# A change to a kernel

A Trainium2 kernel in Tile for eight cores. Each change is traced through the code before it is run; then its result is given, and at the end why.

## The inputs

From the reference program:

~~~python
kernel_name = 'mk_prb_d1_jaxref_r4_b4c94a'
~~~

The reference program's inputs, by name, type and shape, before any split over the cores:

~~~text
L0_attn_x: bfloat16 [4, 2048, 256]
L0_attn_Wq: bfloat16 [256, 256]
L0_attn_bq: bfloat16 [256]
L0_attn_Wk: bfloat16 [256, 256]
L0_attn_bk: bfloat16 [256]
L0_attn_Wv: bfloat16 [256, 256]
L0_attn_bv: bfloat16 [256]
L0_attn_Wp: bfloat16 [256, 256]
L0_attn_bp: bfloat16 [256]
L0_attn_bias_table: bfloat16 [499, 16]
L0_attn_temperature: bfloat16 [1]
L0_ffn_w1: bfloat16 [1024, 256]
L0_ffn_b1: bfloat16 [1024]
L0_ffn_w2: bfloat16 [256, 1024]
L0_ffn_b2: bfloat16 [256]
~~~

## The kernel

This version passes the check below.

~~~python
import numpy as np
import ml_dtypes
import concourse.bass as bass
import concourse.tile as tile
from concourse import mybir
from contextlib import ExitStack
FP = mybir.dt.float32
BF = mybir.dt.bfloat16
ALU = mybir.AluOpType
ACTF = mybir.ActivationFunctionType
AX = mybir.AxisListType
ET = mybir.EngineType
NTOK = 2048
EMB = 256
NH = 16
NHG = 4
NT = 16
WLEN = 768
SLOTS = 3
HEAD_KT = 4
QK_BOUND = 40.0
BUSY = 0
GUARD_ENGINES = [ET.PE, ET.Activation, ET.DVE]
BIAS_BOUND = 20.0
QB = [(0, 512), (512, 256), (768, 128), (896, 128)]
KORD = [0, 1, 2, 3, 4, 5, 8, 9, 10, 11, 12, 13, 6, 7, 14, 15]
BIAS = {(6, 0): 1, (7, 0): 0, (7, 1): 1, (14, 0): 3, (15, 0): 2, (15, 1): 3}
def input_shard_spec():
    return {"L0_attn_x": (("core_a", "core_b"), None, None)}
def kernel(tc, ins, outs):
    nc = tc.nc
    out = outs[0]
    pid = nc.partition_id()
    half = pid % 2
    ident_np = np.eye(128, dtype=np.float32).astype(ml_dtypes.bfloat16)
    ident_d = nc.inline_tensor(ident_np, name="ident_c")
    flip_d = nc.inline_tensor(np.ascontiguousarray(ident_np[::-1]), name="flip_c")
    scr = nc.dram_tensor("bias_scr", [NH, WLEN], BF)
    scr2 = nc.dram_tensor("bias_scr2", [NH, 512], BF)
    with ExitStack() as st:
        con = st.enter_context(tc.sbuf_pool(name="con", bufs=1))
        wk = st.enter_context(tc.sbuf_pool(name="wk", bufs=2))
        pp = st.enter_context(tc.sbuf_pool(name="pp", bufs=5))
        w1p = st.enter_context(tc.sbuf_pool(name="w1p", bufs=1))
        dr = st.enter_context(tc.tile_pool(name="dr", bufs=1, space=bass.MemoryType.DRAM))
        ps_s = st.enter_context(tc.psum_pool(name="ps_s", bufs=2))
        ps_a = st.enter_context(tc.psum_pool(name="ps_a", bufs=1))
        ps_m = st.enter_context(tc.psum_pool(name="ps_m", bufs=1))
        st.enter_context(tc.manual_schedule(engines={ET.Activation, ET.PE, ET.DVE, ET.Pool}))
        nc.scalar.preload_act_table_set("natural_log_exp_and_others")
        xo = con.tile([128, NT, EMB], BF, name="xo")
        xv = ins["L0_attn_x"][0].rearrange("(i two p) c -> two p i c", two=2, p=128)
        own = xv[bass.ds(half, 1)].rearrange("o p i c -> (o p) i c")
        oth = xv[bass.ds(1 - half, 1)].rearrange("o p i c -> (o p) i c")
        nc.sync.dma_start(out=xo[:, 0:2], in_=own[:, 0:2])
        nc.sync.dma_start(out=xo[:, 2:4], in_=own[:, 2:4])
        wraw = {}
        def load_w(nm, eng):
            t = con.tile([128, 2, EMB], BF, name="raw" + nm)
            eng.dma_start(out=t[:], in_=ins["L0_attn_" + nm].rearrange("(k p) c -> p k c", p=128))
            wraw[nm] = t
        load_w("Wk", nc.scalar)
        load_w("Wq", nc.scalar)
        ident = con.tile([128, 128], BF, name="ident")
        nc.scalar.dma_start(out=ident[:], in_=ident_d[:, :])
        brow = con.tile([1, 3, NH, 32], BF, name="brow")
        nc.gpsimd.memset(brow[:], 0.0)
        nc.gpsimd.memset(brow[:, 1, :, 16:17], 1.0)
        tmp1 = con.tile([128, 1], BF, name="tmp1")
        with nc.allow_non_contiguous_dma(reason="padded bias rows"):
            nc.scalar.dma_start(out=tmp1[:], in_=ins["L0_attn_temperature"][:].partition_broadcast(128))
            for k, nm in enumerate(("bq", "bk", "bv")):
                nc.sync.dma_start(out=brow[:, k, :, 0:16], in_=ins["L0_attn_" + nm].rearrange("(o h d) -> o h d", o=1, d=16))
            nc.sync.dma_start(out=xo[:, 4:8], in_=own[:, 4:8])
            load_w("Wv", nc.sync)
        nc.sync.dma_start(out=xo[:, 8:12], in_=oth[:, 0:4])
        tab = con.tile([128, 4, NH], BF, name="tab")
        tv = ins["L0_attn_bias_table"]
        nc.sync.dma_start(out=xo[:, 12:16], in_=oth[:, 4:8])
        flip = con.tile([128, 128], BF, name="flip")
        wpad = {}
        for nm in ("Wk", "Wq"):
            t = con.tile([128, 2, NH, 32], BF, name="pad" + nm)
            nc.gpsimd.memset(t[:], 0.0)
            wpad[nm] = t
        epsb = con.tile([128, 1], FP, name="epsb")
        nc.vector.memset(epsb[:], 1e-5)
        one1 = con.tile([1, 1], BF, name="one1")
        nc.vector.memset(one1[:], 1.0)
        ones = con.tile([128, 128], BF, name="ones")
        nc.vector.memset(ones[:], 1.0 / 1024.0)
        wz = con.tile([128, 512], BF, name="wz")
        nc.vector.memset(wz[:], 0.0)
        vt = con.tile([128, NT, NH, 32], BF, name="vt")
        nc.gpsimd.memset(vt[:, 0:4, :, 16:32], 1.0)
        nc.gpsimd.memset(vt[:, 4:16, :, 16:32], 1.0)
        wp_pad = con.tile([128, NHG, EMB], BF, name="wp_pad")
        w1n = con.tile([128, 8, EMB], BF, name="w1n")
        w2n = con.tile([128, 2, 1024], BF, name="w2n")
        bpb = con.tile([128, EMB], BF, name="bpb")
        b2b = con.tile([128, EMB], BF, name="b2b")
        b1b = con.tile([128, 8], BF, name="b1b")
        sc = con.tile([128, 1], FP, name="sc")
        bqk = con.tile([128, 3, NHG], FP, name="bqk")
        bqs = con.tile([128, NHG], FP, name="bqs")
        bv_b = con.tile([128, NHG], BF, name="bv_b")
        whl = con.tile([NH, WLEN], BF, name="whl")
        nc.gpsimd.memset(wp_pad[:], 0.0)
        nc.gpsimd.memset(tab[:], 0.0)
        nc.gpsimd.memset(whl[:], 0.0)
        def later_loads():
            nc.sync.dma_start(out=tab[:, 0:3, :], in_=tv[0:384, :].rearrange("(k p) h -> p k h", p=128))
            nc.sync.dma_start(out=tab[0:115, 3, :], in_=tv[384:499, :])
            nc.sync.dma_start(out=flip[:], in_=flip_d[:, :])
            nc.sync.dma_start(out=blk[:], in_=blk_d[:, :])
            nc.sync.dma_start(out=w1n[:], in_=ins["L0_ffn_w1"].rearrange("(t p) c -> p t c", p=128))
            nc.sync.dma_start(out=w2n[:], in_=ins["L0_ffn_w2"].rearrange("(t p) c -> p t c", p=128))
            wpv = ins["L0_attn_Wp"].rearrange("(g j d) c -> j d g c", j=4, d=16)
            for j in range(4):
                nc.sync.dma_start(out=wp_pad[32 * j:32 * j + 16, :, :], in_=wpv[j])
            nc.sync.dma_start(out=bpb[:], in_=ins["L0_attn_bp"][:].partition_broadcast(128))
            nc.sync.dma_start(out=b2b[:], in_=ins["L0_ffn_b2"][:].partition_broadcast(128))
            with nc.allow_non_contiguous_dma(reason="tiny"):
                nc.sync.dma_start(out=b1b[:], in_=ins["L0_ffn_b1"].rearrange("(t p) -> p t", p=128))
        mv = con.tile([128, NT, 2], FP, name="mv")
        rstd = con.tile([128, NT], FP, name="rstd")
        xnT = con.tile([128, 2, NTOK], BF, name="xnT")
        kT = con.tile([128, NHG, NTOK], BF, name="kT")
        qT = con.tile([128, NHG, 1024], BF, name="qT")
        xns = {}
        def stats(i0, n):
            bs = [wk.tile([128, 6], FP, name="bs%d" % k) for k in range(n)]
            for k in range(n):
                nc.vector.bn_stats(bs[k][:], xo[:, i0 + k, :])
                if k:
                    nc.vector.bn_aggr(mv[:, i0 + k - 1, :], bs[k - 1][:])
            nc.vector.bn_aggr(mv[:, i0 + n - 1, :], bs[n - 1][:])
        def ln_rstd(i0, n):
            s = slice(i0, i0 + n)
            nc.scalar.activation(rstd[:, s], mv[:, s, 1], ACTF.Ln, bias=epsb[:])
            nc.scalar.activation(rstd[:, s], rstd[:, s], ACTF.Exp, scale=-0.5)
        def ln_apply(c, zs, eng):
            if c not in xns:
                xns[c] = wk.tile([128, 4, EMB], BF, name="xn")
            for z in zs:
                i = 4 * c + z
                eng.tensor_scalar(xns[c][:, z, :], xo[:, i, :], mv[:, i, 0:1], rstd[:, i:i + 1], op0=ALU.subtract, op1=ALU.mult)
        def transp(c, h):
            pt = ps_m.tile([128, 2, 256], BF, name="M")
            for z in range(2):
                for k in range(2):
                    nc.tensor.transpose(pt[:, k, 128 * z:128 * z + 128], xns[c][:, 2 * h + z, 128 * k:128 * k + 128], ident[:])
            a = 512 * c + 256 * h
            nc.vector.tensor_copy(xnT[:, :, a:a + 256], pt[:])
        def proj_mm(p, nm, g, cs):
            for k in range(2):
                nc.tensor.matmul(p, wpad[nm][:, k, 4 * g:4 * g + 4, :].rearrange("p h d -> p (h d)"), xnT[:, k, cs], start=(k == 0), stop=(k == 1))
        def proj_k(g, a, w):
            p = ps_m.tile([128, w], FP, name="M")
            proj_mm(p[:], "Wk", g, slice(a, a + w))
            nc.vector.tensor_scalar_add(kT[:, g, a:a + w], p[:], bqk[:, 1, g:g + 1])
        def proj_q(g, a, w):
            p = ps_m.tile([128, w], FP, name="M")
            proj_mm(p[:], "Wq", g, slice(a, a + w))
            nc.vector.tensor_scalar(qT[:, g, a:a + w], p[:], bqk[:, 0, g:g + 1], sc[:], op0=ALU.add, op1=ALU.mult)
        def proj_v(i, n=1):
            p = ps_m.tile([128, n, EMB], FP, name="M")
            for z in range(n):
                for k in range(2):
                    nc.tensor.matmul(p[:, z, :], xnT[:, k, 128 * (i + z):128 * (i + z) + 128], wraw["Wv"][:, k, :], start=(k == 0), stop=(k == 1))
            nc.vector.tensor_copy(vt[:, i:i + n, :, 0:16], p[:].rearrange("p z (h d) -> p z h d", d=16))
        biasT = con.tile([128, 4, NH, 128], BF, name="biasT")
        t498 = con.tile([NH, 1], FP, name="t498")
        def bias_prep():
            pb = ps_m.tile([NH, 512], BF, name="M")
            for k in range(4):
                nc.tensor.transpose(pb[:, 128 * k:128 * k + 128], tab[:, k, :], ident[:])
            nc.vector.tensor_copy(t498[:], pb[:, 498:499])
            nc.vector.tensor_scalar(whl[:, 0:499], pb[:, 0:499], t498[:], sc[0:NH, :], op0=ALU.subtract, op1=ALU.mult)
            nc.sync.dma_start(out=scr[:, :], in_=whl[:])
            nc.sync.dma_start(out=scr2[:, :], in_=whl[:, bass.ds(half * 256, 512)])
            sa, sb = scr[:, :], scr2[:, :]
            for blk in range(4):
                if blk < 2:
                    src = bass.AP(sa.tensor, 128 * (1 + 2 * blk), [[1, 128], [WLEN, NH], [1, 128]])
                else:
                    src = bass.AP(sb.tensor, 256 * (blk - 2), [[1, 128], [512, NH], [1, 128]])
                nc.sync.dma_start(out=biasT[:, blk], in_=src)
        alpha1 = con.tile([128, 8], FP, name="alpha1")
        b1 = con.tile([128, 8], FP, name="b1")
        w1T = con.tile([128, 2, 1024], BF, name="w1T")
        w2T = con.tile([128, 8, EMB], BF, name="w2T")
        al2 = con.tile([128, EMB], FP, name="al2")
        hT = con.tile([128, 8, 1024], BF, name="hT")
        base = con.tile([128, 8, EMB], FP, name="base")
        cb = con.tile([128, EMB], FP, name="cb")
        sg = w1p.tile([128, 8, EMB], BF, name="sg")
        sl = w1p.tile([128, 8, EMB], BF, name="sl")
        w2r = w1p.tile([128, 8, EMB], BF, name="w2r")
        bvr = con.tile([128, NHG, 128], BF, name="bvr")
        def f_alpha(z):
            nc.vector.tensor_reduce(alpha1[:, z:z + 1], w1n[:, z, :], axis=AX.X, op=ALU.add, apply_absolute_value=True)
            if z == 7:
                nc.vector.tensor_scalar_mul(alpha1[:], alpha1[:], 1.0 / EMB)
                nc.vector.tensor_copy(b1[:], b1b[:])
        def f_sign(dst, src, z):
            s = slice(2 * z, 2 * z + 2)
            nc.vector.tensor_scalar(sg[:, s, :], src[:, s, :], 0.0, None, op0=ALU.is_gt)
            nc.vector.tensor_scalar(sl[:, s, :], src[:, s, :], 0.0, None, op0=ALU.is_lt)
            nc.vector.tensor_sub(dst[:, s, :], sg[:, s, :], sl[:, s, :])
        def f_w1t(q):
            pt = ps_m.tile([128, 2, 256], BF, name="M")
            for k in range(2):
                for t in range(2):
                    nc.tensor.transpose(pt[:, k, 128 * t:128 * t + 128], sg[:, 2 * q + t, 128 * k:128 * k + 128], ident[:])
            nc.vector.tensor_copy(w1T[:, :, 256 * q:256 * q + 256], pt[:])
        def f_w2t(q):
            pt = ps_m.tile([128, 2, EMB], BF, name="M")
            for t in range(2):
                for d in range(2):
                    nc.tensor.transpose(pt[:, t, 128 * d:128 * d + 128], w2n[:, d, 128 * (2 * q + t):128 * (2 * q + t) + 128], ident[:])
            nc.vector.tensor_copy(w2r[:, 2 * q:2 * q + 2, :], pt[:])
        def f_abs(z):
            s = slice(2 * z, 2 * z + 2)
            nc.vector.tensor_mul(sg[:, s, :], w2T[:, s, :], w2r[:, s, :])
        part = {}
        down_done = set()
        def piece(key, n, z, shape, mm, done):
            if z == 0:
                part[key] = ps_m.tile(shape, FP, name="M")
            mm(part[key], z)
            if z == n - 1:
                done(part.pop(key))
        def f_al2(z):
            def mm(p, z):
                for t in (2 * z, 2 * z + 1):
                    nc.tensor.matmul(p[:], ones[:], sg[:, t, :], start=(t == 0), stop=(t == 7))
            piece("al2", 4, z, [128, EMB], mm, lambda p: nc.vector.tensor_copy(al2[:], p[:]))
        def f_cb(z):
            def mm(p, z):
                for g in (2 * z, 2 * z + 1):
                    nc.tensor.matmul(p[:], bvr[:, g, :], wp_pad[:, g, :], start=(g == 0), stop=(g == NHG - 1))
            def done(p):
                nc.vector.tensor_add(cb[:], p[:], bpb[:])
                nc.vector.tensor_add(cb[:], cb[:], b2b[:])
                for i in range(8):
                    nc.gpsimd.tensor_tensor(base[:, i, :], xo[:, i, :], cb[:], op=ALU.add)
            piece("cb", 2, z, [128, EMB], mm, done)
        def f_up(t, small=False):
            if small:
                ps = [pool.tile([128, 1, 512], FP, name=nm) for pool, nm in ((ps_m, "M"), (ps_a, "acc"))]
            else:
                p = ps_s.tile([128, 2, 512], FP, name="S")
                ps = [p[:, 0:1, :], p[:, 1:2, :]]
            for c in range(2):
                for k in range(2):
                    nc.tensor.matmul(ps[c][:, 0, :], w1T[:, k, 128 * t:128 * t + 128], xnT[:, k, 512 * c:512 * c + 512], start=(k == 0), stop=(k == 1))
            hv = hT[:, t, :].rearrange("p (c f) -> p c f", c=2)
            for o, p in [(hv, p[:])] if not small else [(hv[:, c:c + 1, :], ps[c][:]) for c in range(2)]:
                nc.scalar.activation(o, p, ACTF.Gelu, bias=b1[:, t:t + 1], scale=alpha1[:, t:t + 1])
        def f_down(i, z):
            def mm(p, z):
                for t in range(3 * z, min(8, 3 * z + 3)):
                    nc.tensor.matmul(p[:], hT[:, t, 128 * i:128 * i + 128], w2T[:, t, :], start=(t == 0), stop=(t == 7))
            def done(p):
                down_done.add(i)
                yb = wk.tile([128, EMB], FP, name="yb")
                nc.vector.tensor_mul(yb[:], p[:], al2[:])
                nc.gpsimd.tensor_tensor(base[:, i, :], base[:, i, :], yb[:], op=ALU.add)
            piece("down", 3, z, [128, EMB], mm, done)
        attT = con.tile([128, NHG, 1024], BF, name="attT")
        ob = con.tile([128, 8, EMB], BF, name="ob")
        mask = [16 + (i % 16) for i in range(32)]
        accA = con.tile([128, NHG, 512], FP, name="accA")
        groups = [(0, g, 0, HEAD_KT) for g in range(NHG)]
        groups += [(bi, g, HEAD_KT if bi == 0 else 0, NT) for bi in range(len(QB)) for g in range(NHG)]
        units = []
        for bi, g, n0, n1 in groups:
            m = 512 // QB[bi][1]
            for kg in range(n0 // m, n1 // m):
                for j in range(4):
                    units.append((bi, g, n0, n1, kg, j))
        nb0 = NHG * NT * 4
        tiles = [units[i:min(i + SLOTS, nb0)] for i in range(0, nb0, SLOTS)]
        gelu_at = len(tiles)
        tiles += [units[i:i + SLOTS] for i in range(nb0, len(units), SLOTS)]
        state = {}
        fill = []
        ofill = []
        vfill = []
        blk_np = np.zeros((128, 4, 8), dtype=np.float32)
        for j in range(4):
            blk_np[32 * j:32 * j + 16, j] = 1.0
        blk_d = nc.inline_tensor(blk_np.reshape(128, 32).astype(ml_dtypes.bfloat16), name="blk_c")
        blk = con.tile([128, 32], BF, name="blk")
        nrm = con.tile([128, 2, NHG], BF, name="nrm")
        flag = con.tile([1, 1], mybir.dt.int32, name="flag")
        sqs = {}
        def g_sq(k, g):
            src = (kT, qT)[k][:, g, :]
            w = src.shape[-1]
            sqs[k, g] = wk.tile([128, 2048], BF, name="sq")
            nc.gpsimd.tensor_tensor(sqs[k, g][:, 0:w], src, src, op=ALU.mult)
        def g_norm(k, g):
            sq, w = sqs.pop((k, g)), (512, 256)[k]
            p = ps_m.tile([128, 512], FP, name="M")
            for c in range(4):
                nc.tensor.matmul(p[32 * c:32 * c + 32, 0:w], blk[:], sq[:, w * c:w * c + w], start=True, stop=True, tile_position=(0, 32 * c))
            nc.vector.tensor_reduce(nrm[:, k, g:g + 1], p[:, 0:w], axis=AX.X, op=ALU.max)
        def g_flag():
            p = ps_m.tile([NHG, 2, 128], BF, name="M")
            for k in range(2):
                nc.tensor.transpose(p[:, k, :], nrm[:, k, :], ident[:])
            mx = wk.tile([NHG, 2, 4], FP, name="mx")
            nc.vector.tensor_reduce(mx[:], p[:].rearrange("p k (c j r) -> p k j c r", c=4, r=8), axis=AX.XY, op=ALU.max)
            ok = wk.tile([NH, 8], BF, name="ok")
            nc.vector.memset(ok[:], 1.0)
            nc.vector.tensor_mul(mx[:, 0, :], mx[:, 0, :], mx[:, 1, :])
            nc.vector.tensor_scalar(ok[0:NHG, 0:4], mx[:, 0, :], QK_BOUND * QK_BOUND, None, op0=ALU.is_le)
            bm = wk.tile([NH, 1], FP, name="bm")
            nc.vector.tensor_reduce(bm[:], whl[:, 0:499], axis=AX.X, op=ALU.max, apply_absolute_value=True)
            nc.vector.tensor_scalar(ok[:, 4:5], bm[:], BIAS_BOUND, None, op0=ALU.is_le)
            pf = ps_m.tile([1, 1], FP, name="M")
            for j in range(4):
                nc.tensor.matmul(pf[:], ok[0:NHG, j:j + 1], ok[0:NHG, 5:6], start=(j == 0), stop=False)
            nc.tensor.matmul(pf[:], ok[:, 4:5], ok[:, 5:6], start=False, stop=True)
            nc.vector.tensor_copy(flag[:], pf[:])
        def true_max(scratch):
            for g in range(NHG):
                for i in range(8):
                    nm = wk.tile([128, 128], BF, name="nm")
                    nc.vector.memset(nm[:], 0.0)
                    for j in range(4):
                        r = slice(32 * j, 32 * j + 32)
                        mx2 = wk.tile([128, 2], FP, name="mx2")
                        for c in range(2):
                            S = scratch[c]
                            for d in range(2):
                                a = 1024 * c + 512 * d
                                nc.tensor.matmul(S[:, d, :], qT[r, g, 128 * i:128 * i + 128], kT[r, g, a:a + 512], start=True, stop=True, tile_position=(32 * j, 0))
                            for (kt, il), b in BIAS.items():
                                if il == i and kt // 8 == c:
                                    a = 128 * (kt % 4)
                                    nc.tensor.matmul(S[:, (kt // 4) % 2, a:a + 128], biasT[:, b, 4 * g + j, :], flip[:], start=False, stop=True, skip_group_check=True)
                            nc.vector.tensor_reduce(mx2[:, c:c + 1], S[:, 0:2, :].rearrange("p d k -> p (d k)"), axis=AX.X, op=ALU.max)
                        a = 32 * j + 16
                        nc.vector.tensor_tensor(mx2[:, 0:1], mx2[:, 0:1], mx2[:, 1:2], op=ALU.max)
                        nc.vector.tensor_scalar_mul(nm[:, a:a + 1], mx2[:, 0:1], -1.0)
                    pt = ps_m.tile([128, 128], BF, name="M")
                    nc.tensor.transpose(pt[:], nm[:], ident[:])
                    qs = qT[:, g, 128 * i:128 * i + 128]
                    nc.vector.tensor_add(qs, pt[:], qs)
        def redo_block0(scratch):
            true_max(scratch)
            redo.append(1)
            for t, tu in enumerate(tiles[:gelu_at]):
                P = emit_exp(tu, emit_S(tu, scratch[t % 2]))
                for key in sorted(set(u[:4] for u in tu), key=groups.index):
                    emit_AV(key, tu, P)
                    while vfill:
                        vfill.pop(0)()
            redo.pop()
            for k in range(2):
                emit_S(tiles[gelu_at + k], scratch[k])
        redo = []
        def norm_piece(bi, g, accs, den, a, w):
            q0, qw = QB[bi]
            nc.vector.reciprocal(den[:, a:a + w], den[:, a:a + w])
            nc.vector.tensor_mul(attT[:, g, q0 + a:q0 + a + w], accs[:, a:a + w], den[:, a:a + w])
            if g == NHG - 1 and a + w == qw and not redo:
                for i in range(q0 // 128, (q0 + qw) // 128):
                    for z in range(2):
                        ofill.append(lambda i=i, z=z: out_tile(i, z))
                ofill.append(lambda: send_block(bi))
        def out_tile(i, z):
            assert i in down_done
            def mm(p, z):
                for g in (2 * z, 2 * z + 1):
                    nc.tensor.matmul(p[:], attT[:, g, 128 * i:128 * i + 128], wp_pad[:, g, :], start=(g == 0), stop=(g == NHG - 1))
            piece("out", 2, z, [128, EMB], mm, lambda p: nc.vector.tensor_add(ob[:, i, :], p[:], base[:, i, :]))
        def send_block(bi):
            q0, qw = QB[bi]
            i0, n = q0 // 128, qw // 128
            last = bi == len(QB) - 1
            if last:
                every = con.tile([128, 8, EMB], BF, name="every%d" % bi)
                src, pat = ob[:, i0, :], "R p c -> S p R c"
            else:
                every = dr.tile([8, n, 128, EMB], BF, name="every%d" % bi)
                src, pat = ob[:, i0:i0 + n, :], "R p i c -> S R i p c"
            with tc.collective(replica_groups=[list(range(8))], shared_outs=[every[:]], sems=1) as cc:
                (recv,) = cc.sems
                inc = cc.remote_dma_broadcast_einops(every[:], src, remote_sem=recv, repeat=pat)
                cc.wait_inc(recv, inc, acquire=[every[:]])
            if last:
                ov = out.rearrange("b (i two p) c -> two i p b c", two=2, p=128)
                ev = every[:].rearrange("p (b two) c -> two p b c", two=2)
                for t, eng in enumerate((nc.sync, nc.scalar)):
                    eng.dma_start(out=ov[t, i0], in_=ev[t])
                return
            ov = out.rearrange("b (i two q r) c -> two i q b (r c)", two=2, q=16, r=8)
            ev = every[:].rearrange("(b two) i (q r) c -> two i q b (r c)", two=2, q=16)
            for t in range(2):
                for i in range(n):
                    nc.sync.dma_start(out=ov[t, i0 + i], in_=ev[t, i])
        def finish_head_group(key):
            bi, g, n0, n1 = key
            q0, qw = QB[bi]
            acc = state.pop(key)
            if n1 < NT:
                nc.vector.tensor_copy(accA[:, g, :], acc[:])
                return
            accs = wk.tile([128, 512], FP, name="accs")
            den = wk.tile([128, 512], FP, name="den")
            if n0 == 0:
                nc.vector.tensor_copy(accs[:, 0:qw], acc[:, 0:qw])
            else:
                nc.vector.tensor_add(accs[:], acc[:], accA[:, g, :])
            nc.vector.stream_shuffle(den[:, 0:qw], accs[:, 0:qw], mask)
            if bi == len(QB) - 1 and g == NHG - 1:
                for q in (vfill, ofill):
                    while q:
                        q.pop(0)()
                nc.scalar.activation(den[:, 0:qw], den[:, 0:qw], ACTF.Ln)
                nc.scalar.activation(den[:, 0:qw], den[:, 0:qw], ACTF.Exp, scale=-1.0)
                nc.vector.tensor_mul(attT[:, g, q0:q0 + qw], accs[:, 0:qw], den[:, 0:qw])
                for z in range(2):
                    out_tile(q0 // 128, z)
                send_block(bi)
                return
            for a in range(0, qw, 64):
                vfill.append(lambda a=a: norm_piece(bi, g, accs, den, a, 64))
        def emit_S(tu, S=None, busy=0):
            if S is None:
                S = ps_s.tile([128, SLOTS, 512], FP, name="S")
            if busy:
                nc.tensor.matmul(S[:, 0, 0:busy], ones[:], wz[:, 0:busy], start=True, stop=True)
            for z in range(4):
                for s, (bi, g, _, _, kg, j) in enumerate(tu):
                    q0, qw = QB[bi]
                    m = 512 // qw
                    if z >= m:
                        continue
                    r = slice(32 * j, 32 * j + 32)
                    kt = KORD[kg * m + z]
                    nc.tensor.matmul(S[:, s, z * qw:(z + 1) * qw], kT[r, g, 128 * kt:128 * kt + 128], qT[r, g, q0:q0 + qw], start=True, stop=True, tile_position=(32 * j, 0))
            for s, (bi, g, _, _, kg, j) in enumerate(tu):
                q0, qw = QB[bi]
                m = 512 // qw
                for z in range(m):
                    kt = KORD[kg * m + z]
                    for il in range(2):
                        if (kt, il) in BIAS and q0 <= 128 * il < q0 + qw:
                            a = z * qw + 128 * il - q0
                            nc.tensor.matmul(S[:, s, a:a + 128], flip[:], biasT[:, BIAS[(kt, il)], 4 * g + j, :], start=False, stop=True, skip_group_check=True)
            return S
        def emit_exp(tu, S):
            P = pp.tile([128, SLOTS, 512], BF, name="P")
            n = len(tu)
            nc.scalar.activation(P[:, 0:n, :], S[:, 0:n, :], ACTF.Exp)
            return P
        def emit_AV(key, tu, P):
            bi, g, n0, n1 = key
            q0, qw = QB[bi]
            m = 512 // qw
            if key not in state:
                state[key] = ps_a.tile([128, 512], FP, name="acc")
            acc = state[key]
            for z in range(m):
                for s, u in enumerate(tu):
                    if u[:4] != key:
                        continue
                    n, j = u[4] * m + z, u[5]
                    nc.tensor.matmul(acc[32 * j:32 * j + 32, 0:qw], vt[:, KORD[n], 4 * g + j, :], P[:, s, z * qw:(z + 1) * qw], start=(n == n0), stop=(n == n1 - 1), tile_position=(0, 32 * j))
            if any(u[:4] == key and u[4] == n1 // m - 1 and u[5] == 3 for u in tu):
                finish_head_group(key)
                return True
            return False
        def warm_up(n, w=512):
            for _ in range(n):
                nc.tensor.matmul(warm[:, 0:w], ones[:], wz[:, 0:w], start=True, stop=True)
        warm = ps_a.tile([128, 512], FP, name="acc")
        warm_up(15)
        for nm in ("Wk", "Wq"):
            nc.scalar.copy(wpad[nm][:, :, :, 0:16], wraw[nm][:].rearrange("p k (h d) -> p k h d", d=16))
        stats(0, 4)
        ln_rstd(0, 4)
        nc.vector.tensor_scalar(sc[:], tmp1[:], 0.1, 10.0, op0=ALU.max, op1=ALU.min)
        nc.vector.reciprocal(sc[:], sc[:])
        nc.vector.tensor_scalar_mul(sc[:], sc[:], 1.0 / 16.0)
        pbias = ps_m.tile([128, 3, NHG], FP, name="M")
        for k in range(3):
            for g in range(NHG):
                nc.tensor.matmul(pbias[:, k, g:g + 1], brow[:, k, 4 * g:4 * g + 4, :].rearrange("o h d -> o (h d)"), one1[:], start=True, stop=True)
        ln_apply(0, range(4), nc.vector)
        nc.vector.tensor_copy(bqk[:], pbias[:])
        nc.vector.tensor_copy(bv_b[:], pbias[:, 2, :])
        nc.vector.tensor_scalar_mul(bqs[:], bqk[:, 0, :], sc[:])
        pts = [ps_s.tile([128, 512], BF, name="S") for _ in range(2)]
        for z in range(4):
            for k in range(2):
                nc.tensor.transpose(pts[k][:, 128 * z:128 * z + 128], xns[0][:, z, 128 * k:128 * k + 128], ident[:])
        warm_up(2)
        nc.scalar.copy(xnT[:, 1, 0:512], pts[1][:])
        nc.vector.tensor_copy(xnT[:, 0, 0:512], pts[0][:])
        pq = [ps_s.tile([128, 256], FP, name="S") for _ in range(2)]
        pk = ps_m.tile([128, 512], FP, name="M")
        for k in range(2):
            for z in range(2):
                nc.tensor.matmul(pq[z][:], wpad["Wq"][:, k, 0:4, :].rearrange("p h d -> p (h d)"), xnT[:, k, 256 * z:256 * z + 256], start=(k == 0), stop=(k == 1))
        proj_mm(pk[:], "Wk", 0, slice(0, 512))
        warm_up(3)
        stats(4, 2)
        nc.scalar.activation(qT[:, 0, 0:256], pq[0][:], ACTF.Identity, bias=bqs[:, 0:1], scale=sc[:])
        nc.vector.tensor_scalar(qT[:, 0, 256:512], pq[1][:], bqk[:, 0, 0:1], sc[:], op0=ALU.add, op1=ALU.mult)
        nc.vector.tensor_scalar_add(kT[:, 0, 0:128], pk[:, 0:128], bqk[:, 1, 0:1])
        nc.scalar.activation(kT[:, 0, 128:512], pk[:, 128:512], ACTF.Identity, bias=bqk[:, 1, 0:1])
        stats(6, 2)
        later_loads()
        def V(i):
            return lambda: proj_v(i)
        def K(g, a):
            return lambda: proj_k(g, a, 256)
        def Q(g, a):
            return lambda: proj_q(g, a, 256)
        def T(c, h):
            return lambda: transp(c, h)
        def B(i, n):
            return lambda: stats(i, n)
        slot = {
            0: [lambda: proj_v(0, 2), lambda: ln_rstd(4, 4), lambda: ln_apply(1, range(4), nc.gpsimd), B(8, 1)],
            1: [lambda: proj_v(2, 2), B(9, 1)], 2: [Q(1, 0), B(10, 1)], 3: [Q(1, 256), B(11, 1)],
            4: [K(1, 0), B(12, 1)], 5: [T(1, 0), B(13, 1)], 6: [T(1, 1), B(14, 1)], 7: [K(1, 256), B(15, 1)],
            8: [lambda: proj_q(2, 0, 512)], 9: [K(2, 0), lambda: ln_rstd(8, 8)],
            10: [lambda: ln_apply(2, range(4), nc.gpsimd), lambda: ln_apply(3, range(4), nc.gpsimd), K(0, 512)],
            11: [K(0, 768)], 12: [K(2, 256)], 13: [lambda: proj_q(3, 0, 512)], 14: [K(3, 0)], 15: [V(4)],
            16: [V(5), bias_prep], 17: [K(3, 256)], 18: [T(2, 0)], 19: [T(2, 1)], 20: [K(0, 1024)], 21: [K(0, 1280)],
            22: [V(8)], 23: [V(9)], 24: [T(3, 0)], 25: [T(3, 1)], 26: [V(10)], 27: [K(0, 1536)], 28: [V(11)],
            29: [K(0, 1792)], 30: [V(12)], 31: [V(13)], 32: [V(6)], 33: [V(7)], 34: [V(14)], 35: [V(15)],
        }
        def kl(g):
            return [K(g, 256 * c) for c in range(2, 8)]
        def with_sq(fn, k, g):
            def run():
                fn()
                g_sq(k, g)
            return run
        def N(k, g):
            return lambda: g_norm(k, g)
        def klast(g):
            a = kl(g)
            return a[:-1] + [with_sq(a[-1], 0, g)]
        kl1 = klast(1)
        fill += [with_sq(kl1[0], 0, 0)] + kl1[1:] + [lambda q=q: f_w1t(q) for q in range(4)] + [N(0, 0)] + klast(2) + [N(0, 1)]
        fill += [lambda q=q: f_w2t(q) for q in range(4)] + klast(3) + [N(0, 2)]
        fill += [with_sq(lambda g=g, a=a: proj_q(g, a, 256), 1, g) if a > 512 else Q(g, a) for g in range(4) for a in (512, 768)]
        fill += [N(0, 3)] + [N(1, g) for g in range(4)] + [g_flag]
        late = [lambda z=z: f_al2(z) for z in range(4)] + [lambda z=z: f_cb(z) for z in range(2)]
        vfill += [lambda z=z: f_sign(sg, w1n, z) for z in range(4)]
        vlate = [lambda: nc.vector.tensor_copy(bvr[:], bv_b[:].unsqueeze(2).to_broadcast([128, NHG, 128]))] + [lambda z=z: f_alpha(z) for z in range(8)]
        vlate2 = [lambda z=z: f_sign(w2T, w2r, z) for z in range(4)] + [lambda z=z: f_abs(z) for z in range(4)]
        fill2 = late + [lambda i=i, z=z: f_down(i, z) for i in range(8) for z in range(3)]
        pend = []
        ready = []
        for t, tu in enumerate(tiles):
            if t == gelu_at:
                while fill:
                    fill.pop(0)()
                emit_AV(*pend.pop(0)[1:])
                f_up(0)
                while pend:
                    emit_AV(*pend.pop(0)[1:])
                for u in range(1, 7):
                    f_up(u)
                f_up(7, small=True)
                while vfill:
                    vfill.pop(0)()
                ready = [emit_S(tiles[gelu_at + k]) for k in range(2)]
                nc.scalar.preload_act_table_set("natural_log_exp_and_others")
                safe = nc.values_load(flag[:], engines=GUARD_ENGINES, min_val=0, max_val=2 * NH)
                with tc.If(safe < 4 * NHG + NH, preferred_fallthrough_block=False):
                    redo_block0(ready)
                fill += fill2
            S = ready.pop(0) if ready else emit_S(tu, busy=BUSY if (t < 36 or fill or ofill) else 0)
            P = emit_exp(tu, S)
            if t == 40:
                vfill += vlate
            if t == 54:
                vfill += vlate2
            closing = any(p[0] <= t - 2 and p[1] != pend[0][1] for p in pend) if pend else False
            if t >= 28 and vfill and not closing:
                vfill.pop(0)()
            done = False
            while pend and pend[0][0] <= t - 2 and not (done and pend[0][1] not in state):
                done = emit_AV(*pend.pop(0)[1:]) or done
            for fn in slot.get(t, []):
                fn()
            if t >= 36 and t not in (gelu_at, gelu_at + 1):
                first = [fill, ofill] if (len(fill) > 12 or "down" in part) else [ofill, fill]
                for q in first:
                    if q:
                        q.pop(0)()
                        break
            for key in sorted(set(u[:4] for u in tu), key=groups.index):
                pend.append((t, key, tu, P))
        while pend:
            emit_AV(*pend.pop(0)[1:])
            while vfill:
                vfill.pop(0)()
            while ofill:
                ofill.pop(0)()
~~~

## The check

Each version is built for the chip and then run in the instruction-level simulator with its race detector on. The run must end, and the outputs must be finite and agree with the reference within bounds. A version can fail by a data race, a semaphore race, a deadlock, NaN or inf, wrong values, a read of memory that it has not written, or a refusal by the build. The simulator fills memory that was never written with NaN and refuses most reads of bytes that still belong to an earlier tile. Tile gives a tile its slot at its first write; tiles of one tag take their slots in the order in which the code first writes them, while other ready work may be reordered; a deadlock over slots is found when the kernel is built.

## Change 1, to the kernel above

~~~diff
--- before.py
+++ after.py
@@ -19,7 +19,6 @@
 SLOTS = 3
 HEAD_KT = 4
 QK_BOUND = 40.0
-BUSY = 0
 GUARD_ENGINES = [ET.PE, ET.Activation, ET.DVE]
 BIAS_BOUND = 20.0
 QB = [(0, 512), (512, 256), (768, 128), (896, 128)]
@@ -41,6 +40,7 @@
         con = st.enter_context(tc.sbuf_pool(name="con", bufs=1))
         wk = st.enter_context(tc.sbuf_pool(name="wk", bufs=2))
         pp = st.enter_context(tc.sbuf_pool(name="pp", bufs=5))
+        sqp = st.enter_context(tc.sbuf_pool(name="sqp", bufs=3))
         w1p = st.enter_context(tc.sbuf_pool(name="w1p", bufs=1))
         dr = st.enter_context(tc.tile_pool(name="dr", bufs=1, space=bass.MemoryType.DRAM))
         ps_s = st.enter_context(tc.psum_pool(name="ps_s", bufs=2))
@@ -89,7 +89,7 @@
         nc.vector.memset(one1[:], 1.0)
         ones = con.tile([128, 128], BF, name="ones")
         nc.vector.memset(ones[:], 1.0 / 1024.0)
-        wz = con.tile([128, 512], BF, name="wz")
+        wz = pp.tile([128, 512], BF, name="P")
         nc.vector.memset(wz[:], 0.0)
         vt = con.tile([128, NT, NH, 32], BF, name="vt")
         nc.gpsimd.memset(vt[:, 0:4, :, 16:32], 1.0)
@@ -195,7 +195,6 @@
         base = con.tile([128, 8, EMB], FP, name="base")
         cb = con.tile([128, EMB], FP, name="cb")
         sg = w1p.tile([128, 8, EMB], BF, name="sg")
-        sl = w1p.tile([128, 8, EMB], BF, name="sl")
         w2r = w1p.tile([128, 8, EMB], BF, name="w2r")
         bvr = con.tile([128, NHG, 128], BF, name="bvr")
         def f_alpha(z):
@@ -205,9 +204,10 @@
                 nc.vector.tensor_copy(b1[:], b1b[:])
         def f_sign(dst, src, z):
             s = slice(2 * z, 2 * z + 2)
+            sl = wk.tile([128, 2, EMB], BF, name="sl")
             nc.vector.tensor_scalar(sg[:, s, :], src[:, s, :], 0.0, None, op0=ALU.is_gt)
-            nc.vector.tensor_scalar(sl[:, s, :], src[:, s, :], 0.0, None, op0=ALU.is_lt)
-            nc.vector.tensor_sub(dst[:, s, :], sg[:, s, :], sl[:, s, :])
+            nc.vector.tensor_scalar(sl[:], src[:, s, :], 0.0, None, op0=ALU.is_lt)
+            nc.vector.tensor_sub(dst[:, s, :], sg[:, s, :], sl[:])
         def f_w1t(q):
             pt = ps_m.tile([128, 2, 256], BF, name="M")
             for k in range(2):
@@ -299,7 +299,7 @@
         def g_sq(k, g):
             src = (kT, qT)[k][:, g, :]
             w = src.shape[-1]
-            sqs[k, g] = wk.tile([128, 2048], BF, name="sq")
+            sqs[k, g] = sqp.tile([128, 2048], BF, name="sq")
             nc.gpsimd.tensor_tensor(sqs[k, g][:, 0:w], src, src, op=ALU.mult)
         def g_norm(k, g):
             sq, w = sqs.pop((k, g)), (512, 256)[k]
@@ -307,23 +307,25 @@
             for c in range(4):
                 nc.tensor.matmul(p[32 * c:32 * c + 32, 0:w], blk[:], sq[:, w * c:w * c + w], start=True, stop=True, tile_position=(0, 32 * c))
             nc.vector.tensor_reduce(nrm[:, k, g:g + 1], p[:, 0:w], axis=AX.X, op=ALU.max)
-        def g_flag():
+        okf = con.tile([NH, 8], BF, name="okf")
+        def g_bias():
+            bm = wk.tile([NH, 1], FP, name="bm")
+            nc.vector.memset(okf[:], 1.0)
+            nc.vector.tensor_reduce(bm[:], whl[:, 0:499], axis=AX.X, op=ALU.max, apply_absolute_value=True)
+            nc.vector.tensor_scalar(okf[:, 4:5], bm[:], BIAS_BOUND, None, op0=ALU.is_le)
+        def g_heads():
             p = ps_m.tile([NHG, 2, 128], BF, name="M")
             for k in range(2):
                 nc.tensor.transpose(p[:, k, :], nrm[:, k, :], ident[:])
             mx = wk.tile([NHG, 2, 4], FP, name="mx")
             nc.vector.tensor_reduce(mx[:], p[:].rearrange("p k (c j r) -> p k j c r", c=4, r=8), axis=AX.XY, op=ALU.max)
-            ok = wk.tile([NH, 8], BF, name="ok")
-            nc.vector.memset(ok[:], 1.0)
             nc.vector.tensor_mul(mx[:, 0, :], mx[:, 0, :], mx[:, 1, :])
-            nc.vector.tensor_scalar(ok[0:NHG, 0:4], mx[:, 0, :], QK_BOUND * QK_BOUND, None, op0=ALU.is_le)
-            bm = wk.tile([NH, 1], FP, name="bm")
-            nc.vector.tensor_reduce(bm[:], whl[:, 0:499], axis=AX.X, op=ALU.max, apply_absolute_value=True)
-            nc.vector.tensor_scalar(ok[:, 4:5], bm[:], BIAS_BOUND, None, op0=ALU.is_le)
+            nc.vector.tensor_scalar(okf[0:NHG, 0:4], mx[:, 0, :], QK_BOUND * QK_BOUND, None, op0=ALU.is_le)
+        def g_flag():
             pf = ps_m.tile([1, 1], FP, name="M")
             for j in range(4):
-                nc.tensor.matmul(pf[:], ok[0:NHG, j:j + 1], ok[0:NHG, 5:6], start=(j == 0), stop=False)
-            nc.tensor.matmul(pf[:], ok[:, 4:5], ok[:, 5:6], start=False, stop=True)
+                nc.tensor.matmul(pf[:], okf[0:NHG, j:j + 1], okf[0:NHG, 5:6], start=(j == 0), stop=False)
+            nc.tensor.matmul(pf[:], okf[:, 4:5], okf[:, 5:6], start=False, stop=True)
             nc.vector.tensor_copy(flag[:], pf[:])
         def true_max(scratch):
             for g in range(NHG):
@@ -430,11 +432,9 @@
                 return
             for a in range(0, qw, 64):
                 vfill.append(lambda a=a: norm_piece(bi, g, accs, den, a, 64))
-        def emit_S(tu, S=None, busy=0):
+        def emit_S(tu, S=None):
             if S is None:
                 S = ps_s.tile([128, SLOTS, 512], FP, name="S")
-            if busy:
-                nc.tensor.matmul(S[:, 0, 0:busy], ones[:], wz[:, 0:busy], start=True, stop=True)
             for z in range(4):
                 for s, (bi, g, _, _, kg, j) in enumerate(tu):
                     q0, qw = QB[bi]
@@ -553,13 +553,15 @@
         kl1 = klast(1)
         fill += [with_sq(kl1[0], 0, 0)] + kl1[1:] + [lambda q=q: f_w1t(q) for q in range(4)] + [N(0, 0)] + klast(2) + [N(0, 1)]
         fill += [lambda q=q: f_w2t(q) for q in range(4)] + klast(3) + [N(0, 2)]
-        fill += [with_sq(lambda g=g, a=a: proj_q(g, a, 256), 1, g) if a > 512 else Q(g, a) for g in range(4) for a in (512, 768)]
-        fill += [N(0, 3)] + [N(1, g) for g in range(4)] + [g_flag]
+        def QS(g):
+            return with_sq(Q(g, 768), 1, g)
         late = [lambda z=z: f_al2(z) for z in range(4)] + [lambda z=z: f_cb(z) for z in range(2)]
+        fill += [Q(0, 512), QS(0), Q(1, 512), QS(1), N(0, 3), Q(2, 512), QS(2), N(1, 0), Q(3, 512), QS(3), N(1, 1)]
+        fill += late[0:4] + [N(1, 2), N(1, 3), g_heads] + late[4:] + [g_flag]
         vfill += [lambda z=z: f_sign(sg, w1n, z) for z in range(4)]
-        vlate = [lambda: nc.vector.tensor_copy(bvr[:], bv_b[:].unsqueeze(2).to_broadcast([128, NHG, 128]))] + [lambda z=z: f_alpha(z) for z in range(8)]
+        vlate = [g_bias] + [lambda: nc.vector.tensor_copy(bvr[:], bv_b[:].unsqueeze(2).to_broadcast([128, NHG, 128]))] + [lambda z=z: f_alpha(z) for z in range(8)]
         vlate2 = [lambda z=z: f_sign(w2T, w2r, z) for z in range(4)] + [lambda z=z: f_abs(z) for z in range(4)]
-        fill2 = late + [lambda i=i, z=z: f_down(i, z) for i in range(8) for z in range(3)]
+        fill2 = [lambda i=i, z=z: f_down(i, z) for i in range(8) for z in range(3)]
         pend = []
         ready = []
         for t, tu in enumerate(tiles):
@@ -581,7 +583,7 @@
                 with tc.If(safe < 4 * NHG + NH, preferred_fallthrough_block=False):
                     redo_block0(ready)
                 fill += fill2
-            S = ready.pop(0) if ready else emit_S(tu, busy=BUSY if (t < 36 or fill or ofill) else 0)
+            S = ready.pop(0) if ready else emit_S(tu)
             P = emit_exp(tu, S)
             if t == 40:
                 vfill += vlate
~~~

### Trace

1. The hunks, in order.
 - `BUSY` is dropped.
 - A pool `sqp` with `bufs=3` is opened.
 - `wz` moves from `con` to pool `pp` under tag "P".
 - `sl` becomes a per-call `wk` tile `[128, 2, EMB]`, and the `w1p` copy goes.
 - `sq` moves from `wk` (2 slots) to `sqp` (3 slots).
 - `g_flag` is split into `g_bias`, `g_heads` and `g_flag` over a `con` tile `okf`.
 - `emit_S` loses `busy`.
 - The `fill` list is reordered, `late` moves ahead of `gelu_at`, `g_bias` heads `vlate`, and `fill2` keeps only the down pieces.
 - The call of `emit_S` loses its argument.

2. Names. The uses of `BUSY` and `busy` are all removed. `late` is now assigned before `fill += late[0:4]`. `QS` uses `with_sq` and `Q`, both defined above it. `BUSY` was 0, so the removed matmul never existed.

3. Does `wz` in tag "P" block an exp tile or get overwritten? Tag "P" has 5 slots of 3*512*2 = 3072 B, and `wz` needs 1024. The memset is its first write, so it holds one slot. Its readers are `warm_up(15)`, `warm_up(2)` and `warm_up(3)`, all ahead of the tile loop. The first four exps take the other slots. The fifth, t = 4, needs the slot of `wz`, whose last reader is a PE matmul issued before any S matmul. Tile generates that wait, and nothing older depends on P of t = 4. No cycle.

4. Space, per partition in the old kernel.
 - `con`: the large tiles are xo 8192, three raw 3072, brow 3072, two pads 4096, wz 1024, vt 16384, wp_pad 2048, w1n and w2n 8192, whl 1536, xnT 8192, kT 16384, qT 8192, biasT 16384, w1T and w2T 8192, hT 16384, base 8192, al2, cb and bvr 3072, attT 8192, ob 4096, accA 8192 and every3 4096. With the small ones the sum is about 159548.
 - `wk`: 2 * 11676 = 23352. `pp`: 15360. `w1p`: 12288. Total 210548.
 - The change adds 12288 - 8192 for sq, removes 1024 for wz, removes 4096 and adds 2048 for sl, and trades 32 for 16 on ok. Net +1008, so 211556.
 - Rounding small tiles to 32 B adds under 500, giving about 212000. The Trainium skill's SBUF page leaves 224 - 16, about 208 KiB. It fits, by roughly 1 KB.

5. `sl` rotates through two `wk` slots. All its writers and readers are DVE instructions in code order, so slot reuse looks backward only.

6. Can three `sq` slots starve? Fill positions are counted from 0.
 - sq(0,0) is at 0, sq(0,1) at 5, N(0,0) at 10, sq(0,2) at 16, N(0,1) at 17, sq(0,3) at 27 and N(0,2) at 28.
 - sq(1,0) is at 30 and sq(1,1) at 32, with (0,3) live: three live. N(0,3) at 33 frees one.
 - sq(1,2) is at 35, three live; N(1,0) at 36. sq(1,3) is at 38; N(1,1) at 39.
 The live count peaks at 3. Sources: `QS(g)` runs after `Q(g, 512)`, and columns 0:512 of qT were written through t = 13, so the whole qT row exists. kT of group 0 is complete at slot 29.

7. Fill length: 18 + 11 + 11 + 4 + 2 + 1 + 2 + 1 = 50. `gelu_at` is ceil(256/3) = 86. Pops run one per tile at t = 36..85, exactly 50; `ofill` is empty there because group (0,3) closes only at t = 86.

8. Is `okf` set before `g_heads` writes into it? `g_heads` is fill 46, t = 82, and `g_flag` is t = 85. For `g_bias` the `vfill` queue needs running. The sign pieces go at t = 28..31. Group (0,0) has units 64..111, last in tile 37; at t = 39 it finishes and queues 8 norm pieces. `vlate` is appended at t = 40 behind them. Norms go at 40..47, `g_bias` at 48, bvr at 49, alphas from 50. The memset of `okf` is thus earlier in DVE order than the compare of t = 82, and column 5 remains 1. `whl` was written by `bias_prep` at t = 16.

9. `f_al2` now runs at fill 40..43, t = 76..79. Is `sg` already |w2| by then? Alphas run 50..54, then t = 55 is a closing step (tile 53 holds (0,1) and (0,2)) and skips, and the last three go at 56..58. `vlate2`, queued at 54 ahead of the group-1 norms, has signs at 59..62 and products at 63..66. The signs read `w2r`, written by `f_w2t` at fill 18..21, t = 54..57. `f_w1t`, the reader of the earlier `sg`, is t = 42..45, before the overwrite at 59. So the products exist ten tiles before the first read.

10. `f_cb` is fill 47 and 48, t = 83 and 84. It reads `bvr` from t = 49, `wp_pad`, `bpb` and `b2b`, with their loads issued in `later_loads`. The GpSimd adds read xo and cb, both in SBUF, so the operands are legal. `base` is written before any `f_down`.

11. The single "M" slot: does another tile of that tag get first written while an `al2` or `cb` piece is open? Slot work ends at t = 35, the `vfill` items of t = 76..84 are norm pieces with no PSUM, and fill is one list in order, so `al2` opens at 76 and closes at 79 with only its own pieces between. `cb` likewise spans 83..84. Neither is open when `f_up(7, small=True)` or the guard takes the bank.

12. After the gelu: 24 down pieces. Pops resume at t = 88; `len(fill) > 12` holds for 12 pops, t = 88..99, finishing i = 0..3. Then 9 `ofill` items of block 0 at 100..108 meet `assert i in down_done`. The other 12 pieces go at 109..120. Block 1 has 128 units, tiles 86..128, so its out tiles come after i = 4..7 are down.

13. Guard: counts are unchanged, 16 head bits plus 16 bias bits. `flag` is copied at t = 85 before `values_load`. The redo branch touches neither `okf` nor `al2`.

14. Weighing. No fault was met. The riskiest new access is `f_al2` reading `sg` before the gelu, closed by the products at t = 63..66 against t = 76. The thin space margin is the residual doubt. The forecast is a pass.

Verdict before the run: it passes the check (chance of passing: 88 in 100).

### Result

The version passed the check.

## Why change 1 passed

A near version deadlocked:

~~~text
concourse.bass_interp.DeadlockException: Deadlock detected!
Tile M_1634 (needed by I-1635, InstMatmult from kernel.py::308) is waiting for a slot of tag 'M' (without tag= or offset=, a tile's tag is its name) of pool 'ps_m' (bufs=1); all of that tag's slots are held by M_1607.
If the tiles on a line above must be live at the same time, raise bufs= for their tag or give some of them another tag.
Core 0, ins I-1636, InstMatmult from kernel.py::308 deadlocked waiting for instruction I-1635, InstMatmult from kernel.py::308 to start in instruction I-1636
[cut]
~~~

From that version to this one:

~~~diff
--- before.py
+++ after.py
@@ -558,5 +558,5 @@
         late = [lambda z=z: f_al2(z) for z in range(4)] + [lambda z=z: f_cb(z) for z in range(2)]
         fill += [Q(0, 512), QS(0), Q(1, 512), QS(1), N(0, 3), Q(2, 512), QS(2), N(1, 0), Q(3, 512), QS(3), N(1, 1)]
-        fill += late[0:2] + [N(1, 2)] + late[2:4] + [N(1, 3), late[4], g_heads, late[5], g_flag]
+        fill += late[0:4] + [N(1, 2), N(1, 3), g_heads] + late[4:] + [g_flag]
         vfill += [lambda z=z: f_sign(sg, w1n, z) for z in range(4)]
         vlate = [g_bias] + [lambda: nc.vector.tensor_copy(bvr[:], bv_b[:].unsqueeze(2).to_broadcast([128, NHG, 128]))] + [lambda z=z: f_alpha(z) for z in range(8)]
~~~

The place most likely to break was the single slot of tag 'M': `ps_m` has `bufs=1`, and `piece` keeps one tile open from `z == 0` to `z == n - 1`. `al2` needs four pieces and `cb` two, and the change moves both into `fill` among `N(...)`, `g_heads` and `g_flag`, which each write an 'M' tile of their own.

`fill += late[0:4] + [N(1, 2), N(1, 3), g_heads] + late[4:] + [g_flag]` keeps each run unbroken: `al2` at t = 76 to 79, `cb` at 83 and 84. No other 'M' writer falls between.

The near version put `[N(1, 2)]` after `late[0:2]`. At t = 78 its norm matmul needed a new 'M' tile while `al2` still had two pieces to come, and those followed it on the in-order PE stream. The message agrees: M_1634, needed by I-1635, a matmul of `g_norm`, waits because M_1607 holds the slot. M_1607 is likely the `al2` accumulator; the message does not name it. `late[4], g_heads, late[5]` would split `cb` the same way.

The deciding rule, that a tile holds its tag's slot until its last access, comes from the message and the code. The build found this, so the near version yields no program.

On a chip. No chip run of this version is shown, and a pass in the simulator leaves that open.

The trace in hindsight. The forecast was right. Step 11 decided it: it asked whether another 'M' tile is first written while an `al2` or `cb` piece is open, and closed that with t = 76 to 79 and 83 to 84. Recounted and agreeing: 50 fill pops over t = 36..85, a peak of three `sq` tiles, products in `sg` at 63..66, and 211556 bytes before rounding. Step 4's rounding assumes 32 B padding, which gives 444 bytes and 212000 in all; the pass settles that the kernel fits. Step 14 ranked the `sg` read above the 'M' slot as the riskiest access; the near version shows that the slot was the tighter place.

To carry over. When multi-step accumulations are moved within an in-order work list, check for each pool tag with `bufs=1` that no other first write of that tag falls between an accumulation's first and last piece.
